# A change to a kernel

A Trainium2 kernel in raw Bass. Each change is traced through the code before it is run; then its result is given, and at the end why.

## The inputs

From the reference program:

~~~python
kernel_name = 'mk_gnn_ffn_d1_gnn_r8_e6b54f'
_drawn_inputs = setup_inputs
def setup_inputs(seed: int=0):
    np.random.seed(seed)
    _w = jnp.asarray
    def _rec_inputs():
        import jax
        import jax.numpy as jnp
        _gk = jax.random.key(seed)
        x = -0.0006008 + 1.001 * jax.random.normal(jax.random.fold_in(_gk, 1), (6250, 256), jnp.float32)
        src = jax.random.randint(jax.random.fold_in(_gk, 2), (100000,), 0, 6250, jnp.int32)
        dst = jax.random.randint(jax.random.fold_in(_gk, 3), (100000,), 0, 6250, jnp.int32)
        _o = jnp.argsort(dst, stable=True)
        src = src[_o]
        dst = dst[_o]
        return (x, src, dst)
    x, src, dst = _rec_inputs()
    def _L0_gnn_setup():
        import jax, jax.numpy as jnp
        import numpy as np
        N_NODES = 1250
        N_EDGES = 40000
        D_IN = 256
        D_OUT = 256
        key = jax.random.key(seed)
        k1, k2, k3, k4 = jax.random.split(key, 4)
        x = jax.random.normal(k1, (N_NODES, D_IN), dtype=jnp.float32)
        edge_index = jax.random.randint(k2, (2, N_EDGES), 0, N_NODES, dtype=jnp.int64)
        weight = jax.random.normal(k3, (2 * D_IN, D_OUT), dtype=jnp.float32) / np.sqrt(2 * D_IN)
        bias = jax.random.normal(k4, (D_OUT,), dtype=jnp.float32)
        return {'x': x, 'edge_index': edge_index, 'weight': weight, 'bias': bias}
    _L0_gnn_all = _L0_gnn_setup()
    _L0_gnn_in = {k: v for k, v in _L0_gnn_all.items() if k in ('weight', 'bias')}
    del _L0_gnn_all
    def _L0_ffn_setup():
        import math
        import jax, jax.numpy as jnp
        import numpy as np
        CAPACITY_FACTOR = 1.25
        key = jax.random.key(seed)
        ks = jax.random.split(key, 5)
        B, L, D, F, E = (8, 1024, 256, 1024, 8)
        h = jax.random.normal(ks[0], (B, L, D), dtype=jnp.float32)
        gate_w = jax.random.normal(ks[1], (D, E), dtype=jnp.float32) * 0.02
        gate_b = jnp.zeros((E,), dtype=jnp.float32)
        w1 = jax.random.normal(ks[2], (E, D, F), dtype=jnp.float32) * (1.0 / math.sqrt(D))
        b1 = jnp.zeros((E, F), dtype=jnp.float32)
        w2 = jax.random.normal(ks[3], (E, F, D), dtype=jnp.float32) * (1.0 / math.sqrt(F))
        b2 = jnp.zeros((E, D), dtype=jnp.float32)
        return {'h': h, 'gate_w': gate_w, 'gate_b': gate_b, 'w1': w1, 'b1': b1, 'w2': w2, 'b2': b2}
    _L0_ffn_all = _L0_ffn_setup()
    _L0_ffn_in = {k: v for k, v in _L0_ffn_all.items() if k in ('gate_w', 'gate_b', 'w1', 'b1', 'w2', 'b2')}
    del _L0_ffn_all
    return {'x': x, 'src': src, 'dst': dst, 'L0_gnn_weight': _L0_gnn_in['weight'], 'L0_gnn_bias': _L0_gnn_in['bias'], 'L0_ffn_gate_w': _L0_ffn_in['gate_w'], 'L0_ffn_gate_b': _L0_ffn_in['gate_b'], 'L0_ffn_w1': _L0_ffn_in['w1'], 'L0_ffn_b1': _L0_ffn_in['b1'], 'L0_ffn_w2': _L0_ffn_in['w2'], 'L0_ffn_b2': _L0_ffn_in['b2']}
def setup_inputs(seed=0):
    import zlib
    import numpy as np
    out = dict(_drawn_inputs(seed))
    spreads = {'L0_ffn_gate_b': (0.0, 0.1), 'L0_ffn_b1': (0.0, 0.8), 'L0_ffn_b2': (0.0, 0.8)}
    factors = {}
    for name, (base, spread) in spreads.items():
        noise = np.random.default_rng([zlib.crc32(name.encode()), seed]).standard_normal(out[name].shape)
        drawn = base * np.exp(spread * noise) if base else spread * noise
        out[name] = jnp.asarray(drawn.astype(out[name].dtype))
    for name, factor in factors.items():
        out[name] = (out[name] * factor).astype(out[name].dtype)
    return out
~~~

## The kernel

This version passes the check below. Parts that the changes do not touch are left out, as marked.

~~~python
import numpy as np
import concourse.bass as bass
from concourse import mybir
from contextlib import ExitStack
FP32 = mybir.dt.float32
BF16 = mybir.dt.bfloat16
I32 = mybir.dt.int32
I16 = mybir.dt.int16
ALU = mybir.AluOpType
ACT = mybir.ActivationFunctionType
AX = mybir.AxisListType.X
P = 128
N = 6250
D = 256
E_EDGES = 100000
NB = -(-N // P)
LAST = N - (NB - 1) * P
TQ = 4
QE = TQ * P
QH = 98
NQ = 2 * QH
QS = 4
# ... lines 23 to 30 left out
EX = 8
F = 1024
JF = F // P
KD = D // P
CAP = -(-5 * N // (4 * EX))
CH = -(-CAP // P)
SLOTS = CH * P
ROW = 260
C_OFF, C_RSTD, C_GATE, C_NODE = D, D + 1, D + 2, D + 3
EPS = 1e-5
AW = D + 1
TRIPS = NQ // QS
C0 = EX
TABW = 2 * TRIPS + 6
NSLOTS = 2 * TRIPS + EX * CH + 6
RV = EX + 1
DISP_ROWS = EX * SLOTS + P
FAR = 1 << 20
def gnn_moe_layer(nc, x, src, dst, gnn_w, gnn_b, gate_w, gate_b, w1, b1, w2, b2, out):
    ds = bass.ds
    xn_d = nc.dram_tensor("xn_d", (N, D), FP32, kind="Internal").ap()
    disp_d = nc.dram_tensor("disp_d", (DISP_ROWS, ROW), FP32, kind="Internal").ap()
    ctx = ExitStack()
    with ctx:
        def sb(name, shape, dt):
            return ctx.enter_context(nc.sbuf_tensor(name, shape, dt))
# ... lines 57 to 63 left out
        ring = sb("ring", [P, 2 * TQ, AW], FP32)
# ... lines 65 to 67 left out
        sel = sb("sel", [P, 2, TQ, P], FP32)
        ident = sb("ident", [P, P], FP32)
        tri = sb("tri", [P, P], BF16)
        ones = sb("ones", [P, P], BF16)
# ... lines 72 to 83 left out
        b1_t = sb("b1_t", [P, EX * JF], FP32)
        qtab = sb("qtab", [1, NQ + QS, 2], I16)
        ntab = sb("ntab", [1, TABW], I16)
        valid = sb("valid", [P, TABW], FP32)
        ctab = sb("ctab", [1, NSLOTS, 2], I16)
        ends = sb("ends", [1, 2], I16)
        last_f = sb("last_f", [1, 1], FP32)
        seen = sb("seen", [P, EX], FP32)
        taken = sb("taken", [1, EX], FP32)
        xb = sb("xb", [P, D], FP32)
        cat = sb("cat", [P, 2 * D], FP32)
        cat_t = sb("cat_t", [P, 2 * KD, P], FP32)
        row = sb("row", [P, ROW], FP32)
        slot = sb("slot", [P, 1], I32)
        left_i = sb("left_i", [1, EX], I32)
        sm = sb("sm", [P, 32], FP32)
        g8 = sb("g8", [P, 8, EX], FP32)
        hot = sb("hot", [P, EX], BF16)
        bn = sb("bn", [P, 6], FP32)
        xs = sb("xs", [P, ROW], FP32)
        ys = sb("ys", [P, ROW], FP32)
        b2_b = sb("b2_b", [P, D], FP32)
        hid = sb("hid", [P, F], FP32)
# ... lines 107 to 112 stand in the diff
            return flat[:, at:at + n]
        XW = XG * D
        xin = [carve(w1_flat, g * XW, XW) for g in range(NG)]
        at = NG * XW
        bn1 = carve(w1_flat, at, XG * 6)
# ... lines 118 to 133 left out
        ps_a = pb("ps_a", [P, 4, P])
        ps_b = pb("ps_b", [P, 512])
        ps_h = pb("ps_h", [P, F])
        ps_t = pb("ps_t", [P, JF, P])
# ... lines 138 to 144 left out
        sp_turn = sem("sp_turn")
# ... lines 146 to 154 left out
        fill_out = sem("fill_out")
# ... lines 156 to 164 left out
        idx_ready = sem("idx_ready")
        gathered = [sem(f"gathered{s}") for s in range(2 * TQ)]
        ring_free = sem("ring_free")
# ... lines 168 to 176 left out
        cat_ps = sem("cat_ps")
        catt_ready = sem("catt_ready")
        z_ready = sem("z_ready")
        norm_ready = sem("norm_ready")
        x1_ready = sem("x1_ready")
        var2_ready = sem("var2_ready")
        stat2_ready = sem("stat2_ready")
        deg_ready = sem("deg_ready")
        ln2_ready = sem("ln2_ready")
        xl_ready = sem("xl_ready")
        xl_ps = sem("xl_ps")
        xlt_ready = sem("xlt_ready")
        logit_ps = sem("logit_ps")
        logit_ready = sem("logit_ready")
        exp_ready = sem("exp_ready")
# ... lines 192 to 195 left out
        disp_out = sem("disp_out")
        code_ready = sem("code_ready")
        ends_ready = sem("ends_ready")
        xs_in = sem("xs_in")
        ys_in = sem("ys_in")
        xc_ready = sem("xc_ready")
        xc_ps = sem("xc_ps")
        xct_ready = sem("xct_ready")
        hid_ps = sem("hid_ps")
        hid_ready = sem("hid_ready")
        hidt_ps = sem("hidt_ps")
        hidt_ready = sem("hidt_ready")
# ... lines 208 to 212 left out
        def chunks(t):
            return t - (C0 - 1)
        @block.sync
        def _(sp):
# ... lines 217 to 244 left out
            def fill_block(i):
                sp.dma_start(disp_d[0:EX * SLOTS, :].rearrange("(e i p) c -> i p e c", p=P, i=CH)[ds(i, 1), :, :, :]
                             .rearrange("i p e c -> p (i e) c"),
                             hid[:, 0:ROW].rearrange("p (a c) -> p a c", a=1).to_broadcast((P, EX, ROW))
                             ).then_inc(fill_out, 16)
            sp.wait_ge(filler, 1)
            sp.dma_start(disp_d[EX * SLOTS:DISP_ROWS, :], hid[:, 0:ROW]).then_inc(x1_out, 16)
# ... lines 252 to 258 left out
            sp.sem_inc(sp_turn, 1)
# ... lines 260 to 270 left out
            blk, blk2 = sp.alloc_register("node_block"), sp.alloc_register("next_node_block")
            code = [sp.alloc_register(n) for n in ("chunk_row", "chunk_expert")]
            last, end, t_reg = (sp.alloc_register(n) for n in ("last_node_slot", "chunk_end", "slot"))
            def next_block(t, known):
                if known is None:
                    sp.load([blk2], ntab[0:1, ds(t, 1)])
                    return sp.snap(sp.snap(blk2, min_val=0, max_val=NB - 2) * P)
                return known * P
            def load_node(t, known=None, rows=P):
                b = next_block(t, known)
                if not isinstance(t, int):
                    sp.wait_ge(xb_free, t)
                sp.dma_start(xb[0:rows, :], x[ds(b, rows), :]).then_inc(xb_in, 16)
            def load_xs(t):
                sp.sem_inc(sp_turn, 1)
                sp.load(code, ctab[0:1, ds(t, 1), :])
                sp.dma_start(xs[:, :], disp_d[ds(sp.snap(code[0], min_val=0, max_val=EX * SLOTS), P), :]
                             ).then_inc(xs_in, 16)
            def load_ys(t):
                sp.load(code, ctab[0:1, ds(t, 1), :])
                first = sp.snap(code[0], min_val=0, max_val=EX * SLOTS)
                e = sp.snap(code[1], min_val=0, max_val=EX - 1)
                if not isinstance(t, int):
                    sp.wait_ge(res_out, 16 * chunks(t))
                sp.dma_start(ys[:, :], disp_d[ds(first, P), :]).then_inc(ys_in, 16)
                sp.dma_start(b2_b[:, :], b2[ds(e, 1), :].to_broadcast((P, D))).then_inc(ys_in, 16)
            def trip(t, node=True, chunk=True, known=None, rows=P, next_known=None, next_rows=P, next_node=True,
                     weights=False, prev=True):
                if weights:
                    fill_block(t)
                    load_weights(t, 0)
                    load_weights(t, 1)
                if node:
                    if known is None:
                        sp.load([blk], ntab[0:1, ds(t, 1)])
                    b = sp.snap(sp.snap(blk, min_val=0, max_val=NB - 2) * P) if known is None else known * P
                    sp.wait_ge(x1_ready, t + 1)
                    sp.dma_start(out[ds(b, rows), :], row[0:rows, 0:D]).then_inc(x1_out, 16)
                    if next_node:
                        load_node(t + 1, next_known, next_rows)
                if chunk:
                    sp.wait_ge(code_ready, chunks(t))
                    sp.wait_ge(xc_ready, chunks(t))
                    if prev:
                        sp.sem_inc(sp_turn, 1)
                        sp.wait_ge(disp_out, 16 * t)
                        sp.wait_ge(x1_out, 16 * t)
                    load_xs(t + 1)
                    load_ys(t)
            sp.wait_ge(qtab_ready, 2)
            sp.wait_ge(x1_out, 16)
            sp.sem_inc(sp_turn, 1)
            load_node(0)
            load_xs(C0)
            load_ys(C0 - 1)
            with sp.Fori(0, C0) as t:
                trip(t, chunk=False, weights=True)
            with sp.Fori(C0, TRIPS) as t:
                trip(t)
            sp.load([last], ends[0:1, 0:1])
            sp.reg_mov(t_reg, TRIPS)
            with sp.While(lambda: sp.snap(t_reg) + 1 < sp.snap(last)):
                trip(sp.snap(t_reg, min_val=TRIPS, max_val=TABW - 4))
                sp.reg_add(t_reg, t_reg, 1)
            trip(sp.snap(t_reg, min_val=TRIPS, max_val=TABW - 4), next_known=NB - 1, next_rows=LAST)
            sp.reg_add(t_reg, t_reg, 1)
            trip(sp.snap(t_reg, min_val=TRIPS, max_val=TABW - 3), known=NB - 1, rows=LAST, next_node=False)
# ... lines 338 to 340 left out
            sp.wait_ge(disp_out, 16 * sp.snap(t_reg))
            sp.wait_ge(x1_out, 16 * sp.snap(t_reg))
            sp.wait_ge(ends_ready, 1)
            sp.sem_inc(sp_turn, 1)
# ... lines 345 to 348 left out
            sp.wait_ge(ys_in, 32 * (sp.snap(t_reg) - C0 + 1))
            sp.wait_ge(xs_in, 16 * (sp.snap(t_reg) - C0 + 1))
            sp.sem_inc(sp_turn, 1)
        @block.gpsimd
        def _(pool):
# ... lines 354 to 365 left out
            pool.memset(ring[:, :, D:AW], 1.0).then_inc(pool_step, 1)
# ... lines 367 to 381 left out
            pool.memset(hid[:, C_NODE:C_NODE + 1], float(FAR)).then_inc(filler, 1)
# ... lines 383 to 395 left out
            for view, dram in ((gb_sb[:, :], gnn_b.rearrange("(a n) -> a n", a=1).to_broadcast((P, D))),
                               (gateb_sb[:, :], gate_b.rearrange("(a n) -> a n", a=1).to_broadcast((P, EX))),
                               (gw_sb[:, :, :], gnn_w.rearrange("(k p) n -> p k n", p=P)),
                               (gatew_sb[:, :, :], gate_w.rearrange("(k p) n -> p k n", p=P))):
                pool.dma_start(view, dram).then_inc(const_in, 16)
# ... lines 401 to 411 stand in the diff
                    bass.IndirectOffsetOnAxis(ap=idx[:, k * TQ + j:k * TQ + j + 1], axis=0)
                ).then_inc(gathered[(k % 2) * TQ + j], 16)
            def dispatch(t, rows=P, fill=False):
                pool.wait_ge(x1_out, 16)
                if fill:
                    pool.sem_inc(pool_turn, 1)
                    pool.wait_ge(fill_out, 16 * (t + 1))
                    pool.sem_inc(pool_turn, 1)
# ... lines 420 to 426 stand in the diff
                pool.sem_inc(pool_turn, 1)
# ... lines 428 to 458 stand in the diff
        @block.scalar
        def _(act):
            def rsqrt_start(to, of, tmp, plus=0.0):
                act.activation(tmp, of, ACT.Ln, bias=plus)
                act.drain()
                return act.activation(to, tmp, ACT.Exp, scale=-0.5)
# ... lines 465 to 472 left out
            for m, to in enumerate((dst_t, src_t)):
                for h, ps in enumerate((ps_a, ps_t)):
                    act.wait_ge(edges_t, 2 * m + h + 1)
                    act.activation(to[:, h * QH:(h + 1) * QH, :].rearrange("p q j -> p j q"),
                                   ps[:, 0:TQ, 0:QH], ACT.Copy).then_inc(edges_copied, 1)
            act.wait_ge(edges_t, 5)
            act.activation(b1_t[:, :], ps_a[:, 0, 0:EX * JF], ACT.Copy).then_inc(edges_copied, 1)
            for g in range(NG):
                act.wait_ge(rstd_ready, g // 2 + 1)
                for b in range(XA):
                    c = g * XG + b
                    last = act.activation(xin[g][:, b * D:(b + 1) * D], xin[g][:, b * D:(b + 1) * D], ACT.Identity,
                                          scale=rstd1[:, c:c + 1], bias=off1[:, c:c + 1])
# ... lines 486 to 489 left out
            blk = act.alloc_register("node_block")
            code = [act.alloc_register(n) for n in ("chunk_row", "chunk_expert")]
            last, end, t_reg = (act.alloc_register(n) for n in ("last_node_slot", "chunk_end", "slot"))
            def prepare_node(t, known=None):
                act.wait_ge(xb_in, 16 * (t + 1))
                act.wait_ge(deg_ready, t + 1)
                act.activation(cat[:, 0:D], xb[:, :], ACT.Identity, scale=rstd1[:, ds(known, 1)],
# ... lines 497 to 503 stand in the diff
                    known = act.snap(blk, min_val=0, max_val=NB - 2)
                if prev:
                    act.wait_ge(xl_ps, t + 1)
# ... lines 507 to 553 stand in the diff
            with act.Fori(C0, TRIPS) as t:
                trip(t)
# ... lines 556 to 571 stand in the diff
            pe.sem_inc(ring_free, 2 * TQ)
            pe.sem_inc(xl_ps, 1)
            pe.sem_inc(y_ready, 1)
            pe.sem_inc(visit_done, 2)
            pe.wait_ge(consts, 1)
# ... lines 577 to 587 left out
            pe.transpose(ps_a[:, 0, 0:EX * JF], b1_r, ident[0:EX * JF, 0:EX * JF]).then_inc(edges_t, 1)
# ... lines 589 to 599 left out
            regs = [pe.alloc_register(f"quad_blocks{i}") for i in range(2 * QS)]
            next_regs = [pe.alloc_register(f"next_quad_blocks{i}") for i in range(2 * QS)]
            code = [pe.alloc_register(m) for m in ("chunk_row", "chunk_expert")]
            last, end, t_reg = (pe.alloc_register(m) for m in ("last_node_slot", "chunk_end", "slot"))
            pe.wait_ge(qtab_ready, 2)
            def visit(t, k, s, final, between=()):
# ... lines 606 to 619 stand in the diff
            def quad(t, k, between):
                pe.reg_mov(b, regs[2 * k])
                with pe.While(lambda: pe.snap(b) < pe.snap(regs[2 * k + 1])):
                    pe.wait_ge(sel_ready, pe.snap(n) + 1)
                    pe.wait_ge(acc_done, pe.snap(n) + 2)
                    visit(t, k, (k + 1) % 2, False)
                    pe.reg_add(n, n, 1)
                    pe.reg_add(b, b, 1)
                pe.wait_ge(sel_ready, pe.snap(n) + 1)
                pe.wait_ge(acc_done, pe.snap(n) + 1)
                visit(t, k, k % 2, True, between)
                pe.reg_add(n, n, 1)
            def trip(t, quads=True, node=True, prev=True, chunk=True, rows=P):
                c = chunks(t)
                expert = []
                def load_expert():
# ... lines 636 to 642 left out
                def cat_transposes():
# ... lines 644 to 646 left out
                    last_.then_inc(cat_ps, 1)
                def xc_transposes():
                    pe.wait_ge(xc_ready, c)
                    for k in range(KD):
                        last_ = pe.transpose(ps_t[:, k, :], hid[:, k * P:(k + 1) * P], ident[:, :])
                    last_.then_inc(xc_ps, 1)
                def linear(h):
                    if h == 0:
                        pe.wait_ge(catt_ready, t + 1)
# ... lines 656 to 658 left out
                    if h == 1:
                        last_.then_inc(z_ready, 1)
                def up(h):
                    if h == 0:
                        pe.wait_ge(xct_ready, c)
# ... lines 664 to 667 left out
                    last_.then_inc(hid_ps, 1)
                def hid_transposes(h):
                    pe.wait_ge(hid_ready, 2 * c - 1 + h)
                    for j in range(h * 4, h * 4 + 4):
                        last_ = pe.transpose(ps_t[:, j, :], hid[:, j * P:(j + 1) * P], ident[:, :])
                    last_.then_inc(hidt_ps, 1)
                def down(js):
                    for j in js:
# ... lines 676 to 679 left out
                        if j % 4 == 0:
                            pe.wait_ge(hidt_ready, 2 * c - 1 + j // 4)
# ... lines 682 to 685 left out
                def xl_transposes():
                    pe.wait_ge(xl_ready, t + 1)
                    for k in range(KD):
                        last_ = pe.transpose(ps_a[:, k, :], cat[:, D + k * P:D + (k + 1) * P], ident[:, :])
                    last_.then_inc(xl_ps, 1)
                def gate():
                    pe.wait_ge(xlt_ready, t + 1)
# ... lines 693 to 696 left out
                def counts():
# ... lines 698 to 703 left out
                def steps(*parts_):
                    def run():
                        for on, f, *args in parts_:
                            if on:
                                f(*args)
                    return run
                plan = [[steps((prev, gate), (chunk, load_expert)),
# ... lines 711 to 713 left out
                        [steps((node, linear, 0)),
                         steps((node, linear, 1)),
                         steps((chunk, up, 0)),
                         steps()],
                        [steps((prev, counts), (chunk, up, 1), (quads, load_quads)),
                         steps((chunk, hid_transposes, 0)),
                         steps((chunk, hid_transposes, 1)),
                         steps((chunk, down, (0, 1)))],
                        [steps((chunk, down, (2, 3))),
# ... lines 723 to 734 stand in the diff
            pe.wait_ge(weights_in, 16 * EX * (KD + JF // 4))
            with pe.Fori(C0, TRIPS) as t:
                trip(t)
            pe.load([last], ends[0:1, 0:1])
            pe.reg_mov(t_reg, TRIPS)
            with pe.While(lambda: pe.snap(t_reg) < pe.snap(last) + 1):
                trip(pe.snap(t_reg, min_val=0, max_val=TABW - 2), quads=False)
# ... lines 742 to 750 left out
        def _(dve):
# ... lines 752 to 755 left out
            dve.sem_inc(acc_done, 1)
            def edge_lists():
# ... lines 758 to 761 left out
                rows = dst_f[0:QH, :].rearrange("p (h e) -> p h e", h=2)
# ... lines 763 to 777 left out
            def slot_tables():
# ... lines 779 to 784 left out
                step = 1
# ... lines 786 to 798 left out
                step = 1
# ... lines 800 to 835 left out
            def rstds(first, groups):
# ... lines 837 to 847 left out
                dve.scalar_tensor_tensor(out=off1[:, lo:hi], in0=mean, scalar=-1.0, in1=rstd1[:, lo:hi],
                                         op0=ALU.mult, op1=ALU.mult).then_inc(rstd_ready, 1)
# ... lines 850 to 873 left out
            def quad_rows(q, k):
                dve.tensor_copy(idx[:, k * TQ:(k + 1) * TQ], src_t[:, ds(q, 1), :]).then_inc(idx_ready, 1)
            def select(q, s, b):
                dve.scalar_tensor_tensor(
# ... lines 878 to 881 left out
                    op0=ALU.add, op1=ALU.is_equal).then_inc(sel_ready, 1)
            def add(s, b):
                to = acc[:, ds(b * AW, AW)]
                dve.tensor_tensor(to, to, ps_q[s][:, 0:AW], ALU.add).then_inc(acc_done, 1)
# ... lines 886 to 896 left out
            blk = dve.alloc_register("node_block")
# ... lines 898 to 926 left out
            def prepare_node(t, known=None):
                c = block_of(t, known)
                dve.tensor_copy(sm[:, 26:27], node_id[:, ds(c, 1)])
                dve.tensor_scalar(sm[:, 21:22], acc[:, ds(c * AW + D, 1)], 1.0, None, ALU.max)
                dve.drain()
                dve.reciprocal(sm[:, 21:22], sm[:, 21:22]).then_inc(deg_ready, 1)
            def chains(*steps):
                steps = [list(c) for c in steps if c]
                for r in range(max([len(c) for c in steps], default=0)):
                    if r:
                        dve.drain()
                    for c in steps:
                        if r < len(c):
                            c[r]()
            def nothing():
                pass
            def finish_row(t):
                def s0():
# ... lines 945 to 948 left out
                def s1():
                    dve.tensor_tensor(g8[:, 6, :], g8[:, 6, :], hot[:, :], ALU.mult)
                    dve.tensor_tensor(seen[:, :], ps_b[:, D + EX:D + 2 * EX], seen[:, :], ALU.add)
                def s2():
                    dve.tensor_reduce(sm[:, 22:23], g8[:, 6, :], AX, ALU.max)
                def s3():
                    dve.tensor_scalar(sm[:, 23:24], sm[:, 22:23], float(CAP), float(EX * SLOTS), ALU.is_gt, ALU.mult)
                    dve.tensor_tensor(sm[:, 24:25], sm[:, 22:23], sm[:, 24:25], ALU.add)
                def s4():
                    dve.tensor_tensor(slot[:, :], sm[:, 23:24], sm[:, 24:25], ALU.add).then_inc(row_ready, 1)
                return [s0, s1, s2, s3, s4]
            def new_row(t):
                dve.wait_ge(norm_ready, t + 1)
                half_newton(sm[:, 0:1], sm[:, 2:3], sm[:, 3:4])
                dve.drain()
# ... lines 964 to 970 stand in the diff
                dve.drain().then_inc(xb_free, 1)
                dve.tensor_tensor(row[:, 0:D], row[:, 0:D], gb_sb[:, :], ALU.add).then_inc(x1_ready, 1)
                dve.drain()
                dve.bn_stats(bn[:, :], row[:, 0:D])
# ... lines 975 to 977 left out
                dve.tensor_scalar(sm[:, 10:11], sm[:, 9:10], EPS, None, ALU.add).then_inc(var2_ready, 1)
            def normalise_row(t):
                dve.wait_ge(ln2_ready, t + 1)
                half_newton(sm[:, 10:11], sm[:, 12:13], sm[:, 13:14])
                dve.tensor_scalar(sm[:, 14:15], sm[:, 8:9], sm[:, 12:13], -1.0, ALU.mult, ALU.mult)
                dve.drain()
# ... lines 984 to 989 stand in the diff
                    dve.tensor_tensor(g8[:, 0, :], ps_b[:, D + 2 * EX:D + 3 * EX], gateb_sb[:, :], ALU.add)
                def s1():
                    dve.tensor_reduce(sm[:, 16:17], g8[:, 0, :], AX, ALU.max, negate=True).then_inc(logit_ready, 1)
                def s2():
                    dve.wait_ge(exp_ready, t + 1)
                    dve.reciprocal(sm[:, 18:19], sm[:, 17:18])
# ... lines 996 to 1004 stand in the diff
                def s7():
                    dve.tensor_scalar(sm[:, 19:20], sm[:, 25:26], valid[:, ds(t, 1)], None, ALU.mult)
                def s8():
# ... lines 1008 to 1018 stand in the diff
                def s2():
                    dve.tensor_reduce(sm[0:1, 27:28], cand, AX, ALU.max)
                def s3():
                    dve.tensor_scalar(hit, rev[0:1, :], sm[0:1, 27:28], None, ALU.is_equal)
                    dve.tensor_scalar(sm[0:1, 28:29], sm[0:1, 27:28], 1.0, -1.0, ALU.max, ALU.mult)
                def s4():
                    dve.tensor_tensor(take, hit, taken[:, :], ALU.mult)
                    dve.tensor_scalar(ctab[0:1, ds(t + 1, 1), 1], sm[0:1, 28:29], float(EX), None, ALU.add)
                def s5():
                    dve.tensor_reduce(sm[0:1, 29:30], take, AX, ALU.max)
                    dve.scalar_tensor_tensor(out=taken[:, :], in0=hit, scalar=float(P), in1=taken[:, :],
                                             op0=ALU.mult, op1=ALU.add)
                def s6():
                    dve.scalar_tensor_tensor(out=sm[0:1, 30:31], in0=sm[0:1, 27:28], scalar=float(-SLOTS),
                                             in1=sm[0:1, 29:30], op0=ALU.mult, op1=ALU.add)
                def s7():
# ... lines 1035 to 1041 stand in the diff
                def s0():
                    if node:
                        dve.wait_ge(cat_ps, t + 1)
                    dve.wait_ge(y_ready, c)
                    dve.wait_ge(ys_in, 32 * c)
                    dve.tensor_tensor(y[:, :], ps_b[:, 0:D], b2_b[:, :], ALU.add).then_inc(y_read, 1)
                def s1():
                    dve.tensor_scalar(y[:, :], y[:, :], ys[:, C_GATE:C_GATE + 1], None, ALU.mult)
                def s2():
                    dve.tensor_scalar(lim, y[:, :], -1e4, 1e4, ALU.max, ALU.min)
                    dve.tensor_tensor(keep, y[:, :], y[:, :], ALU.is_equal)
                def s3():
                    dve.tensor_tensor(lim, lim, keep, ALU.mult)
                def s4():
                    dve.tensor_scalar(keep.bitcast(I32), y[:, :], 0.0, 0.0, ALU.mult, ALU.is_equal)
                def s5():
                    dve.copy_predicated(lim, keep.bitcast(I32), y[:, :])
                    dve.tensor_copy(node_i[:, :], ys[:, C_NODE:C_NODE + 1])
                def s6():
                    dve.tensor_tensor(ys[:, 0:D], lim, ys[:, 0:D], ALU.add)
                def s7():
                    dve.sem_inc(res_ready, 1)
                return [s0, s1, s2, s3, s4, s5, s6, s7]
            def trip(t, quads=True, node=True, prev=True, chunk=True, next_node=True, next_known=None):
                if quads:
                    dve.load(next_regs, qtab[0:1, ds(t * QS + QS, QS), :])
# ... lines 1068 to 1074 stand in the diff
                chains(result(t, node) if chunk else [],
                       ([nothing] if chunk else []) + finish_row(t) if prev else [])
                if quads:
                    add_last(t, 2)
                    select_quad(t, 3)
                    for now, then in zip(regs, next_regs):
                        dve.reg_mov(now, then)
                if node:
                    new_row(t)
                if quads:
                    add_last(t, 3)
                if node:
                    normalise_row(t)
                if quads:
                    select_quad(t + 1, 0)
                if node and next_node:
                    prepare_node(t + 1, next_known)
# ... lines 1092 to 1153 left out
~~~

## The check

Each version is built for the chip and then run in the instruction-level simulator with its race detector on. The run must end, and the outputs must be finite and agree with the reference within bounds. A version can fail by a data race, a semaphore race, a deadlock, NaN or inf, wrong values, a read of memory that it has not written, or a refusal by the build. The simulator fills memory that was never written with NaN and refuses most reads of bytes that still belong to an earlier tile. The race detector takes semaphore waits and drains, with what follows from them, as order. Queue order serves between TensorE's matmuls and transposes, except in the row-tile case below; on another engine it does not order a compute instruction's write after an earlier compute instruction's read, whatever the distance. It also counts as data races, when nothing orders them, two engines on one PSUM bank and 32-partition quadrant, reads included; two matmuls from different row tiles of one tiling mode into one bank and quadrant; and two Pool instructions in which different Q7 cores both read or both write the same 16 partitions, the cores being counted from each operand's start partition. A wait on an engine's compute instruction covers its earlier compute instructions. Most reads of SBUF or PSUM bytes last written under another tensor's name are refused, padding included.

## Change 1, to the kernel above

~~~diff
--- before.py
+++ after.py
@@ -107,6 +107,7 @@
         hid_t = sb("hid_t", [P, JF, P], FP32)
         xc_t = hid_t[:, 0:KD, :]
         node_i = sb("node_i", [P, 1], I32)
+        sent = sb("sent", [P, ROW], FP32)
         w1_flat = w1_sb[:, :, :].rearrange("p k f -> p (k f)")
         w2_flat = w2_sb[:, :, :].rearrange("p j f -> p (j f)")
         def carve(flat, at, n):
@@ -401,11 +402,9 @@
             pool.wait_ge(xn_out, 16 * (NG + 2))
             last, end, t_reg = (pool.alloc_register(n) for n in ("last_node_slot", "chunk_end", "slot"))
             def gather(t, k, j):
-                turn = pool.snap(t * QS + (k + 1))
                 if j == 0:
-                    pool.wait_ge(idx_ready, turn)
-                free = pool.snap((t * QS + k) * TQ + j + 1)
-                pool.wait_ge(ring_free, free)
+                    pool.wait_ge(idx_ready, t * QS + (k + 1))
+                pool.wait_ge(ring_free, (t * QS + k) * TQ + j + 1)
                 pool.sem_inc(pool_turn, 1)
                 pool.indirect_dma_start(
                     ring[:, (k % 2) * TQ + j, 0:D], None, xn_d[:, :],
@@ -420,7 +419,7 @@
                 pool.wait_ge(row_ready, t + 1)
                 pool.sem_inc(pool_turn, 1)
                 pool.indirect_dma_start(
-                    disp_d[:, :], bass.IndirectOffsetOnAxis(ap=slot[0:rows, 0:1], axis=0), row[0:rows, :], None,
+                    disp_d[:, :], bass.IndirectOffsetOnAxis(ap=slot[0:rows, 0:1], axis=0), sent[0:rows, :], None,
                     bounds_check=EX * SLOTS - 1, oob_is_err=False).then_inc(disp_out, 16)
             def results(t):
                 pool.wait_ge(res_ready, chunks(t))
@@ -428,31 +427,40 @@
                 pool.indirect_dma_start(
                     out[:, :], bass.IndirectOffsetOnAxis(ap=node_i[:, 0:1], axis=0), ys[:, 0:D], None,
                     bounds_check=N - 1, oob_is_err=False).then_inc(res_out, 16)
-            def trip(t, quads=True, prev=True, chunk=True, rows=P):
-                for k in range(QS):
-                    for j in range(TQ):
-                        if quads:
-                            gather(t, k, j)
+            def quad(t, k):
+                for j in range(TQ):
+                    gather(t, k, j)
+            def scatters(t, prev=True, chunk=True, rows=P, fill=False):
                 if prev:
-                    dispatch(t, rows, fill=not chunk)
+                    dispatch(t, rows, fill)
                 if chunk:
                     results(t)
+            quad(0, 0)
             with pool.Fori(0, C0) as t:
-                trip(t, chunk=False)
-            with pool.Fori(C0, TRIPS) as t:
-                trip(t)
+                for k in range(1, QS):
+                    quad(t, k)
+                quad(t + 1, 0)
+                scatters(t, chunk=False, fill=True)
+            with pool.Fori(C0, TRIPS - 1) as t:
+                for k in range(1, QS):
+                    quad(t, k)
+                quad(t + 1, 0)
+                scatters(t)
+            for k in range(1, QS):
+                quad(TRIPS - 1, k)
+            scatters(TRIPS - 1)
             pool.load([last], ends[0:1, 0:1])
             pool.reg_mov(t_reg, TRIPS)
             with pool.While(lambda: pool.snap(t_reg) < pool.snap(last) + 1):
-                trip(pool.snap(t_reg), quads=False)
+                scatters(pool.snap(t_reg))
                 pool.reg_add(t_reg, t_reg, 1)
-            trip(pool.snap(t_reg), quads=False, rows=LAST)
+            scatters(pool.snap(t_reg), rows=LAST)
             pool.reg_add(t_reg, t_reg, 1)
             pool.wait_ge(ends_ready, 1)
             pool.sem_inc(pool_turn, 1)
             pool.load([end], ends[0:1, 1:2])
             with pool.While(lambda: pool.snap(t_reg) < pool.snap(end)):
-                trip(pool.snap(t_reg), quads=False, prev=False)
+                scatters(pool.snap(t_reg), prev=False)
                 pool.reg_add(t_reg, t_reg, 1)
             results(pool.snap(t_reg))
             pool.wait_ge(res_out, 16 * (pool.snap(t_reg) - C0 + 1))
@@ -497,7 +505,7 @@
                                bias=off1[:, ds(known, 1)])
                 act.activation(cat[:, D:2 * D], acc[:, ds(known * AW, D)], ACT.Identity, scale=sm[:, 21:22]
                                ).then_inc(cat_ready, 1)
-            def trip(t, node=True, prev=True, chunk=True, known=None):
+            def late_trip(t, node=True, prev=True, known=None):
                 c = chunks(t)
                 if node and known is None:
                     act.load([blk], ntab[0:1, ds(t, 1)])
@@ -507,47 +515,72 @@
                     act.activation(cat_t[:, 0:KD, :], ps_a[:, 0:KD, :], ACT.Copy).then_inc(xlt_ready, 1)
                 if node:
                     prepare_node(t, known)
-                if chunk:
-                    act.wait_ge(xs_in, 16 * c)
-                    act.activation(hid[:, 0:D], xs[:, 0:D], ACT.Identity, scale=xs[:, C_RSTD:C_RSTD + 1],
-                                   bias=xs[:, C_OFF:C_OFF + 1]).then_inc(xc_ready, 1)
-                    act.load(code, ctab[0:1, ds(t, 1), :])
-                    e = act.snap(code[1], min_val=0, max_val=EX - 1)
+                if prev:
+                    exponent(t)
                 if node:
                     act.wait_ge(cat_ps, t + 1)
                     act.activation(cat_t[:, :, :], ps_a[:, :, :], ACT.Copy).then_inc(catt_ready, 1)
+                chunk_rows(c)
+                act.load(code, ctab[0:1, ds(t, 1), :])
+                e = act.snap(code[1], min_val=0, max_val=EX - 1)
+                act.wait_ge(xc_ps, c)
+                act.activation(xc_t, ps_t[:, 0:KD, :], ACT.Copy).then_inc(xct_ready, 1)
+                if node:
+                    row_norm(t)
+                hidden(c, e)
+                if node:
+                    next_row(t)
+            def chunk_rows(c):
+                act.wait_ge(xs_in, 16 * c)
+                act.activation(hid[:, 0:D], xs[:, 0:D], ACT.Identity, scale=xs[:, C_RSTD:C_RSTD + 1],
+                               bias=xs[:, C_OFF:C_OFF + 1]).then_inc(xc_ready, 1)
+            def exponent(t):
+                act.wait_ge(logit_ready, t + 1)
+                act.activation(g8[:, 1, :], g8[:, 0, :], ACT.Exp, bias=sm[:, 16:17],
+                               accum_out=sm[:, 17:18]).then_inc(exp_ready, 1)
+            def row_norm(t):
+                act.wait_ge(z_ready, t + 1)
+                act.activation(hid_t[:, KD:2 * KD, :], ps_a[:, 0:KD, :], ACT.Square,
+                               accum_out=sm[:, 0:1])
+                act.drain()
+                rsqrt_start(sm[:, 2:3], sm[:, 0:1], sm[:, 1:2]).then_inc(norm_ready, 1)
+            def hidden(c, e):
+                for h in range(2):
+                    act.wait_ge(hid_ps, 2 * c - 1 + h)
+                    act.activation(hid[:, h * 512:(h + 1) * 512], ps_h[:, h * 512:(h + 1) * 512],
+                                   ACT.Copy).then_inc(hid_ready, 1)
+                for h in range(2):
+                    act.wait_ge(hidt_ps, 2 * c - 1 + h)
+                    for j in range(h * 4, h * 4 + 4):
+                        done = act.activation(hid_t[:, j, :], ps_t[:, j, :], ACT.Relu,
+                                              bias=b1_t[:, ds(e * JF + j, 1)])
+                    done.then_inc(hidt_ready, 1)
+            def next_row(t):
+                act.wait_ge(var2_ready, t + 1)
+                rsqrt_start(sm[:, 12:13], sm[:, 10:11], sm[:, 11:12]).then_inc(ln2_ready, 1)
+                act.wait_ge(stat2_ready, t + 1)
+                act.activation(cat[:, D:2 * D], row[:, 0:D], ACT.Identity, scale=row[:, C_RSTD:C_RSTD + 1],
+                               bias=row[:, C_OFF:C_OFF + 1]).then_inc(xl_ready, 1)
+            def trip(t, chunk=True):
+                c = chunks(t)
+                act.load([blk], ntab[0:1, ds(t, 1)])
+                act.wait_ge(xl_ps, t + 1)
+                act.activation(cat_t[:, 0:KD, :], ps_a[:, 0:KD, :], ACT.Copy).then_inc(xlt_ready, 1)
+                prepare_node(t, act.snap(blk, min_val=0, max_val=NB - 2))
+                if chunk:
+                    chunk_rows(c)
+                    act.load(code, ctab[0:1, ds(t, 1), :])
+                    e = act.snap(code[1], min_val=0, max_val=EX - 1)
+                act.wait_ge(cat_ps, t + 1)
+                act.activation(cat_t[:, :, :], ps_a[:, :, :], ACT.Copy).then_inc(catt_ready, 1)
                 if chunk:
                     act.wait_ge(xc_ps, c)
                     act.activation(xc_t, ps_t[:, 0:KD, :], ACT.Copy).then_inc(xct_ready, 1)
-                if prev:
-                    act.wait_ge(logit_ready, t + 1)
-                    act.activation(g8[:, 1, :], g8[:, 0, :], ACT.Exp, bias=sm[:, 16:17],
-                                   accum_out=sm[:, 17:18]).then_inc(exp_ready, 1)
-                if node:
-                    act.wait_ge(z_ready, t + 1)
-                    act.activation(hid_t[:, KD:2 * KD, :], ps_a[:, 0:KD, :], ACT.Square,
-                                   accum_out=sm[:, 0:1])
-                    act.drain()
-                    rsqrt_start(sm[:, 2:3], sm[:, 0:1], sm[:, 1:2]).then_inc(norm_ready, 1)
+                exponent(t)
+                row_norm(t)
                 if chunk:
-                    for h in range(2):
-                        act.wait_ge(hid_ps, 2 * c - 1 + h)
-                        act.activation(hid[:, h * 512:(h + 1) * 512], ps_h[:, h * 512:(h + 1) * 512],
-                                       ACT.Copy).then_inc(hid_ready, 1)
-                if chunk:
-                    for h in range(2):
-                        act.wait_ge(hidt_ps, 2 * c - 1 + h)
-                        for j in range(h * 4, h * 4 + 4):
-                            done = act.activation(hid_t[:, j, :], ps_t[:, j, :], ACT.Relu,
-                                                  bias=b1_t[:, ds(e * JF + j, 1)])
-                        done.then_inc(hidt_ready, 1)
-                if node:
-                    act.wait_ge(var2_ready, t + 1)
-                    rsqrt_start(sm[:, 12:13], sm[:, 10:11], sm[:, 11:12]).then_inc(ln2_ready, 1)
-                if node:
-                    act.wait_ge(stat2_ready, t + 1)
-                    act.activation(cat[:, D:2 * D], row[:, 0:D], ACT.Identity, scale=row[:, C_RSTD:C_RSTD + 1],
-                                   bias=row[:, C_OFF:C_OFF + 1]).then_inc(xl_ready, 1)
+                    hidden(c, e)
+                next_row(t)
             with act.Fori(0, C0) as t:
                 trip(t, chunk=False)
             act.wait_ge(fill_out, 16 * C0)
@@ -556,16 +589,16 @@
             act.load([last], ends[0:1, 0:1])
             act.reg_mov(t_reg, TRIPS)
             with act.While(lambda: act.snap(t_reg) < act.snap(last)):
-                trip(act.snap(t_reg, min_val=0, max_val=TABW - 3))
+                late_trip(act.snap(t_reg, min_val=0, max_val=TABW - 3))
                 act.reg_add(t_reg, t_reg, 1)
-            trip(act.snap(t_reg, min_val=0, max_val=TABW - 2), known=NB - 1)
+            late_trip(act.snap(t_reg, min_val=0, max_val=TABW - 2), known=NB - 1)
             act.reg_add(t_reg, t_reg, 1)
-            trip(act.snap(t_reg, min_val=0, max_val=TABW - 1), node=False)
+            late_trip(act.snap(t_reg, min_val=0, max_val=TABW - 1), node=False)
             act.reg_add(t_reg, t_reg, 1)
             act.wait_ge(ends_ready, 1)
             act.load([end], ends[0:1, 1:2])
             with act.While(lambda: act.snap(t_reg) < act.snap(end)):
-                trip(act.snap(t_reg, min_val=0, max_val=NSLOTS - 1), node=False, prev=False)
+                late_trip(act.snap(t_reg, min_val=0, max_val=NSLOTS - 1), node=False, prev=False)
                 act.reg_add(t_reg, t_reg, 1)
         @block.tensor
         def _(pe):
@@ -606,14 +639,14 @@
                 ps = ps_q[s]
                 for j in range(TQ):
                     pe.wait_ge(gathered[(k % 2) * TQ + j], 16 * (2 * t + k // 2 + 1))
-                    width = AW if j < TQ - 1 else D
-                    mm = pe.matmul(ps[:, 0:width], sel[:, s, j, :], ring[:, (k % 2) * TQ + j, 0:width],
+                    mm = pe.matmul(ps[:, 0:AW], sel[:, s, j, :], ring[:, (k % 2) * TQ + j, 0:AW],
                                    start=(j == 0), stop=(j == TQ - 1), skip_group_check=True)
                     if final:
                         mm.then_inc(ring_free, 1)
                     if j == TQ - 1:
-                        mm = pe.matmul(ps[:, D:AW], sel[:, s, j, :], ring[:, (k % 2) * TQ + j, D:AW],
-                                       start=False, stop=True, skip_group_check=True)
+                        if final:
+                            mm = pe.matmul(ps[:, AW + 1:AW + 2], ones[:, :], ones[:, 0:1], start=True, stop=True,
+                                           skip_group_check=True)
                         mm.then_inc(visit_done, 1)
                     if j < len(between):
                         between[j]()
@@ -723,12 +756,14 @@
                          steps((chunk, down, (4, 5))),
                          steps((chunk, down, (6, 7))),
                          steps((node, xl_transposes), (quads, turn_quads))]]
-                for k in range(QS):
-                    if quads:
+                if quads:
+                    for k in range(QS):
                         quad(t, k, plan[k])
-                    else:
-                        for step in plan[k]:
-                            step()
+                else:
+                    steps((prev, gate), (node, cat_transposes), (chunk, load_expert), (node, linear, 0),
+                          (node, linear, 1), (prev, counts), (chunk, xc_transposes), (chunk, up, 0), (chunk, up, 1),
+                          (chunk, hid_transposes, 0), (chunk, hid_transposes, 1), (chunk, down, (0, 1, 2, 3)),
+                          (node, xl_transposes), (chunk, down, (4, 5, 6, 7)))()
             pe.load(regs, qtab[0:1, 0:QS, :])
             with pe.Fori(0, C0) as t:
                 trip(t, chunk=False)
@@ -964,7 +999,6 @@
                 dve.tensor_tensor(sm[:, 4:5], sm[:, 3:4], sm[:, 2:3], ALU.mult)
                 dve.drain()
                 dve.wait_ge(x1_out, 16 * (t + 1))
-                dve.wait_ge(disp_out, 16 * (t + 1))
                 dve.scalar_tensor_tensor(out=row[:, 0:D], in0=ps_a[:, 0:KD, :].rearrange("p k d -> p (k d)"), scalar=sm[:, 4:5], in1=xb[:, :],
                                          op0=ALU.mult, op1=ALU.add)
                 dve.tensor_copy(row[:, C_NODE:C_NODE + 1], sm[:, 26:27])
@@ -984,6 +1018,12 @@
                 dve.tensor_tensor(row[:, C_RSTD:C_RSTD + 1], sm[:, 13:14], sm[:, 12:13], ALU.mult)
                 dve.tensor_tensor(row[:, C_OFF:C_OFF + 1], sm[:, 13:14], sm[:, 14:15], ALU.mult)
                 dve.drain().then_inc(stat2_ready, 1)
+            def send_copy(t):
+                def copy():
+                    if not isinstance(t, int):
+                        dve.wait_ge(disp_out, 16 * t)
+                    dve.tensor_copy(sent[:, :], row[:, :])
+                return [nothing, copy]
             def route(t):
                 def s0():
                     dve.wait_ge(logit_ps, t + 1)
@@ -996,9 +1036,9 @@
                 def s3():
                     dve.tensor_scalar(g8[:, 2, :], g8[:, 1, :], sm[:, 18:19], None, ALU.mult)
                 def s4():
-                    dve.tensor_reduce(row[:, C_GATE:C_GATE + 1], g8[:, 2, :], AX, ALU.max)
+                    dve.tensor_reduce(sent[:, C_GATE:C_GATE + 1], g8[:, 2, :], AX, ALU.max)
                 def s5():
-                    dve.scalar_tensor_tensor(out=g8[:, 3, :], in0=g8[:, 2, :], scalar=row[:, C_GATE:C_GATE + 1],
+                    dve.scalar_tensor_tensor(out=g8[:, 3, :], in0=g8[:, 2, :], scalar=sent[:, C_GATE:C_GATE + 1],
                                              in1=rev9[:, :], op0=ALU.is_equal, op1=ALU.mult)
                 def s6():
                     dve.tensor_reduce(sm[:, 25:26], g8[:, 3, :], AX, ALU.max)
@@ -1008,11 +1048,15 @@
                     dve.tensor_scalar(hot[:, :], rev9[:, :], sm[:, 19:20], None, ALU.is_equal).then_inc(hot_ready, 1)
                 return [s0, s1, s2, s3, s4, s5, s6, s7, s8]
             def choose(t, whole=True):
-                lim, least = (float((CAP // P) * P), float(P)) if whole else (float(CAP), 1.0)
-                have, cand, hit, take = (g8[0:1, r, :] for r in (4, 5, 4, 7))
+                least = float(P) if whole else 1.0
+                have, cand, hit, take, full = (g8[0:1, r, :] for r in (4, 5, 4, 7, 7))
                 def s0():
-                    dve.scalar_tensor_tensor(out=have, in0=seen[0:1, :], scalar=lim, in1=taken[:, :],
+                    dve.scalar_tensor_tensor(out=have, in0=seen[0:1, :], scalar=float(CAP), in1=taken[:, :],
                                              op0=ALU.min, op1=ALU.subtract)
+                    if whole:
+                        dve.tensor_scalar(full, seen[0:1, :], float(CAP), float(P - 1), ALU.is_ge, ALU.mult)
+                def top_up():
+                    dve.tensor_tensor(have, have, full, ALU.add)
                 def s1():
                     dve.scalar_tensor_tensor(out=cand, in0=have, scalar=least, in1=rev[0:1, :],
                                              op0=ALU.is_ge, op1=ALU.mult)
@@ -1035,7 +1079,7 @@
                     dve.tensor_scalar(ctab[0:1, ds(t + 1, 1), 0], sm[0:1, 30:31], float(EX * SLOTS), None, ALU.add)
                 def s8():
                     dve.sem_inc(code_ready, 1)
-                return [s0, s1, s2, s3, s4, s5, s6, s7, s8]
+                return [s0] + ([top_up] if whole else []) + [s1, s2, s3, s4, s5, s6, s7, s8]
             def result(t, node):
                 c = chunks(t)
                 y, keep, lim = b2_b, cat[:, 0:D], cat[:, D:2 * D]
@@ -1068,7 +1112,8 @@
                     dve.wait_ge(cat_ready, t + 1)
                     add_last(t, 0)
                     select_quad(t, 1)
-                chains(route(t) if prev else [], choose(t, whole=prev) if chunk else [])
+                chains(route(t) if prev else [], choose(t, whole=prev) if chunk else [],
+                       send_copy(t) if prev else [])
                 if quads:
                     add_last(t, 1)
                     select_quad(t, 2)
~~~

### Trace

1. The diff in order:
 - `sent` [P, 260] FP32 is added.
 - `gather` loses its two `snap` calls.
 - The dispatch scatter reads `sent` instead of `row`.
 - Pool issues `quad(t + 1, 0)` before `scatters(t)`.
 - ACT splits into `trip` and `late_trip`; the late one moves `exponent` before `cat_ps` and `chunk_rows` after `catt_ready`.
 - PE `visit` uses full width AW, plus a `ones` matmul into `ps[:, AW+1:AW+2]` on final visits.
 - PE trips without quads get a new step order.
 - DVE `new_row` loses `wait_ge(disp_out, 16 * (t + 1))`; `send_copy` is added.
 - The gate value moves to `sent`.
 - `choose` gets `full` and `top_up` in `g8` row 7.

2. Space. `sent` costs 1040 bytes per partition. The total cannot be formed from the printed lines, and growth is small.

3. Who writes `sent`? `dve.tensor_copy(sent[:, :], row[:, :])` writes all 260 columns in round 1, and route's s4 writes `C_GATE` in round 4. `chains` puts `dve.drain()` between rounds, so the gate value lands last. `row_ready` comes from `finish_row` s4, several drains later, and Pool waits `row_ready >= t + 1`. At t=0 the copy reads `row` before `new_row(0)`, including `C_GATE`, which nothing printed now writes. The old dispatch(0) already sent whole `row` before `new_row(0)`, with its features unwritten by any printed line; a row initialisation would be in the omitted memsets. This stays a small uncertainty.

4. WAR on `sent`. dispatch(t-1) raises `disp_out` to 16t. `send_copy(t)` waits 16t before writing: t=0 waits 0, t=9 waits 144, the sum of dispatches 0..8. The same wait protects `slot`, rewritten later in the same trip. `row` is rewritten in `new_row(t)` after the copy and drains. Its output DMA is held by `x1_out >= 16 * (t + 1)`, and ACT's read precedes `norm_ready`. The removed wait is covered for SBUF.

5. Did the removed wait order anything in DRAM? Formerly `x1_ready` implied dispatch(t) done before `load_xs(t + 1)`. Now SP has only `disp_out >= 16 * t`. `choose(t)` reads `seen` before `finish_row(t)` adds to it, so chosen slots belong to dispatches 0..t-1. dispatch(t) writes higher slots. An empty choice reads rows from EX*SLOTS=8192, outside the scatter bound. The byte sets are disjoint.

6. Does `full` break that? CAP=977, SLOTS=1024. With seen>=977 and taken=896, have=81+127=208, so the final chunk is taken. Then taken=1024 gives 977-1024+127=80 <128. With seen=976, have=80 and no choice. In the final mode have=-47 <1. Ranks above CAP get an out-of-bounds slot, so rows 977..1023 stay filler with node FAR. A concurrent dispatch cannot touch this chunk. `full` in row 7 is read in round 1 and `take` overwrites it later, after drains; `hit` replaces `have` after s1. The computation of `ends` is left out; its treatment of taken=1024 is not visible.

7. Can Pool's lookahead deadlock? Gather (t+1,0,j) waits ring_free 16t+17+j. The seed is 8, so it needs 16t+9+j final matmuls, namely through quad (t,2), matmul j. For t=0, j=3: value 20 = 8+12, exactly quads 0..2. PE's intervening steps need x rows, xs and hidden tiles, none from dispatch(t). `result(t)` needs `ys_in` 32c, from `load_ys(t-1)`, whose `res_out` wait is for results(t-1). `new_row(t)` no longer needs dispatch(t), which is what would have been delayed. SP's `load_ys(t)` waits results(t), after Pool's gathers, and has already issued `load_xs(t+1)`. The caller of `quad_rows` is left out; the printed blocking waits give no cycle.

8. Gather counts. `quad(0,0)`, then k=1..3 and (t+1,0) for t up to TRIPS-2=47, then TRIPS-1=48 with k=1..3: each of 196 quads occurs once, in order. Dispatches 0..48 then continue from TRIPS. The first C0 trips still wait `fill_out >= 16 * (t + 1)`.

9. The visit. In a final visit j=3's real matmul increments `ring_free`; the `ones` matmul increments `visit_done`. Otherwise the real matmul increments `visit_done`. One increment each, same totals. The real matmul now includes column D with `start=(j == 0)`, covering 0:257 from j=0. The `ones` matmul at column 258 clears bits, not data, as the Trainium skill's PSUM page states, and nothing accumulates afterwards until the next start. It precedes `visit_done`, so DVE's read of the bank is ordered. `ones` is BF16 for both operands and follows the constants wait. The shape of `ps_q` is left out; 259 columns fit a 512-column bank.

10. Late trips, PE against ACT. ACT: xlt, prepare, exponent, catt, chunk_rows, xct, row_norm, hidden, next_row. PE: gate, cat transposes, linear 0/1, counts, xc transposes, up, hid transposes, down 0..3, xl, down 4..7. Exponent needs only gate through DVE. In DVE round 1, route s1 increments `logit_ready` before `send_copy` waits. linear needs catt, already issued; counts needs `hot`, fed by `exp_ready`; xc needs chunk_rows, which needs only `load_xs(t)`. row_norm needs z, already done; hidden follows up. Xl needs `new_row`, after norm. No cycle.

11. Buffers in late trips. The Square writes `hid_t` 2:4 after z_ready(t), behind all prior down matmuls on PE. `hid` is overwritten after previous `hidt_ps`. Xl before down 4..7 uses ps_a, not ps_b, and cat is not touched by down. The next ACT copy reads ps_a while PE writes ps_b, and gate waits `xlt_ready`. cat_t's second write follows `cat_ps`, behind gate. Counts against DVE's y read in ps_b rests on waits in the omitted body of `counts`; both still sit after `hot_ready`, as their relation did.

12. Ordinary ACT trips keep the former order: xl copy, node, chunk rows, catt, xct, exponent, norm, hidden, next row. The `known=None` load precedes its snap.

13. Weighing: omitted `ends`, row initialisation and `ps_q` width leave some doubt, but no printed line reaches a fault. The riskiest new access is the copy into `sent` while a scatter may read it; `dve.wait_ge(disp_out, 16 * t)` closes it. The forecast is a pass.

Verdict before the run: it passes the check (chance of passing: 77 in 100).

### Result

The version failed with a semaphore race.

~~~text
SemaphoreRace: SP (I-142) increments semaphore 123:fill_out from 16 to 32 and is not ordered after Pool (I-864)'s wait for it >= 16, which can be met by SP (I-142) (incremented it to 16) and also by this update: on hardware the wait may pass after either.
~~~

## Trying a fix

SP's increment of `fill_out` from 16 to 32 is `fill_block(1)`; Pool's wait for 16 is in `dispatch(0)`. Before the change, `new_row(t)` waited `disp_out >= 16 * (t + 1)` ahead of `x1_ready`. SP reaches `fill_block(t + 1)` only after `x1_ready >= t + 1`, so `dispatch(t)`, with its `fill_out` wait, came first. Deleting that DVE wait broke the chain: `send_copy(t)` waits only 16t, which covers `dispatch(t - 1)`. Pool's `quad(t + 1, 0)` also delays `dispatch(t)`. A repair must order each fill after the previous dispatch's wait. Waiting `disp_out >= 16 * i` in `fill_block(i)` does so and leaves `new_row` free; restoring the DVE wait would undo the separation of `row` from the scatter. `fill_block` is the only printed producer of these counts.

~~~diff
--- before.py
+++ after.py
@@ -245,4 +245,5 @@
                 load_x(g)
             def fill_block(i):
+                sp.wait_ge(disp_out, 16 * i)
                 sp.dma_start(disp_d[0:EX * SLOTS, :].rearrange("(e i p) c -> i p e c", p=P, i=CH)[ds(i, 1), :, :, :]
                              .rearrange("i p e c -> p (i e) c"),
~~~

At i=1 SP waits for 16, which `dispatch(0)` supplies only after its `fill_out` wait; later fills follow likewise. `dispatch(i)` cannot disturb SP's wait, because it needs `fill_block(i)`. No cycle appears: `dispatch(i - 1)` needs quads through (i - 1, 2) and `row_ready >= i`, with their printed SP loads already issued. Counts and space stay unchanged. The main remaining risk is another order that the removed wait supplied to a left-out line. Chance of passing: 77 in 100.

The patched version passed the check.

The run confirms that waiting for the previous dispatch removes the race; the patched version was not run on a chip. It cures the fault, and gives up the overlap of `fill_block(t + 1)` with `dispatch(t)`, which the original lacked too. "A repair must order each fill after the previous dispatch's wait" is too strong: `sp.wait_ge(fill_out, 16 * i)` would order the increment after those already counted, which also suffices.

## Why change 1 failed

An increment that a wait for at least a count did not count is safe if it is ordered after that wait, or after the increments the wait counted. The rule is the check's, and the Trainium skill's page on DMA bandwidth and descriptors supports it: two DMAs in flight on one semaphore can together reach a count before the first has landed. On a chip, with fills in flight together, a dispatch may start while filler is outstanding. `send_copy(0)` copies `row` before `new_row(0)`, so `dispatch(0)` carries no node's row; later dispatches have waits which the next fill can help to meet in the same way.

The trace in hindsight. Step 8 stopped short: "The first C0 trips still wait `fill_out >= 16 * (t + 1)`" is true of the code, but the step checked only that the wait exists and its threshold, not what else could raise the semaphore meanwhile.

Step 4 found the deleted wait "covered for SBUF" by the one for 16t, which holds for the bytes of SBUF and says nothing of the semaphores. Step 5 stated the lost chain itself, "Formerly `x1_ready` implied dispatch(t) done before `load_xs(t + 1)`", but followed it only to the bytes of `disp_d`. The same `x1_ready` wait in SP's trip(t) also stood before `fill_block(t + 1)`, which the next trip issues under `weights`.

Running SP by hand through trips 0 and 1 shows the second fill issued with no printed wait that follows dispatch(0) or the landing of the first fill. Only the body of `load_weights` is left out there, and the run shows that it supplies no such order. Step 13's "no printed line reaches a fault" was therefore false.

The counts of steps 4, 6, 7 and 8 hold, and the patched version leaves them unchanged.

To carry over. When a wait is deleted or weakened, follow its chain to every later increment on the engines behind it, and check that each increment that some wait for at least a count did not count is still ordered after that wait, or after the increments which that wait counted.
